# A change to a kernel

A Trainium2 kernel in Tile for eight cores. Each change is traced through the code before it is run; then its result is given, and at the end why.

## The inputs

From the reference program:

~~~python
kernel_name = 'mk_cond_seq_d2_seqx_r2_dd6e07'
~~~

The reference program's inputs, by name, type and shape, before any split over the cores:

~~~text
x: bfloat16 [8, 1024, 512]
cond_2048: bfloat16 [8, 1024]
mask_BxS_ff1: bfloat16 [8, 1024]
L0_cond_norm_w: bfloat16 [512]
L0_cond_norm_b: bfloat16 [512]
L0_cond_q_w: bfloat16 [512, 512]
L0_cond_q_b: bfloat16 [512]
L0_cond_k_w: bfloat16 [512, 512]
L0_cond_k_b: bfloat16 [512]
L0_cond_v_w: bfloat16 [512, 512]
L0_cond_v_b: bfloat16 [512]
L0_cond_emb_w: bfloat16 [1024, 1024]
L0_cond_emb_b: bfloat16 [1024]
L0_cond_sb_norm_w: bfloat16 [512]
L0_cond_sb_norm_b: bfloat16 [512]
L0_cond_out_w: bfloat16 [512, 512]
L0_cond_out_b: bfloat16 [512]
L1_cond_ln_g: bfloat16 [512]
L1_cond_ln_b: bfloat16 [512]
L1_cond_ada_w: bfloat16 [1536, 1024]
L1_cond_ada_b: bfloat16 [1536]
L1_cond_in_proj_w: bfloat16 [2048, 512]
L1_cond_conv_w: bfloat16 [1024, 4]
L1_cond_conv_b: bfloat16 [1024]
L1_cond_x_proj_w: bfloat16 [96, 1024]
L1_cond_dt_proj_w: bfloat16 [1024, 64]
L1_cond_dt_proj_b: bfloat16 [1024]
L1_cond_A_log: bfloat16 [1024, 16]
L1_cond_D_param: bfloat16 [1024]
L1_cond_out_proj_w: bfloat16 [512, 1024]
~~~

## The kernel

This version passes the check below. Parts that the changes do not touch are left out, as marked.

~~~python
import concourse.bass as bass
import concourse.tile as tile
from concourse import mybir
BF = mybir.dt.bfloat16
F32 = mybir.dt.float32
I32 = mybir.dt.int32
ALU = mybir.AluOpType
ACTF = mybir.ActivationFunctionType
AX = mybir.AxisListType
T = 1024
D = 512
H = 16
DI = 1024
N = 16
TB = 256
# ... lines 16 to 25 stand in the diff
        "x": (ax, None, None),
        "cond_2048": (ax, None),
        "mask_BxS_ff1": (ax, None),
    }
def kernel(tc, ins, outs):
    nc = tc.nc
    out_d = outs[0]
    V, S, G, PE, SY = nc.vector, nc.scalar, nc.gpsimd, nc.tensor, nc.sync
    from contextlib import ExitStack
    with ExitStack() as es:
        cp = es.enter_context(tc.sbuf_pool(name="const", bufs=1))
# ... lines 37 to 46 stand in the diff
        xs = su.tile([128, 8, D], BF, name="xs", bufs=1)
        x_r = ins["x"].rearrange("b (s p) d -> (b p) s d", p=128)
        for s in range(4):
            (SY if s % 2 == 0 else S).dma_start(out=xs[:, 2 * s:2 * s + 2, :], in_=x_r[:, 2 * s:2 * s + 2, :])
        vrow = su.tile([128, 2, 128], BF, name="vrow", bufs=1)
        V.memset(vrow[:].rearrange("p a c -> p (a c)"), 0.0)
        rows = {}
        def ld_rows(grp, items):
            r0 = 0
            for k, n in items:
                rows[k] = (grp, r0, n)
                if k in ("cond_2048", "mask_BxS_ff1"):
                    G.dma_start(out=vrow[r0:r0 + n, grp, :], in_=ins[k].rearrange("b (r c) -> (b r) c", c=128))
                elif k in ("L0_cond_q_b", "L0_cond_k_b"):
                    G.dma_start(out=vrow[r0:r0 + 5, grp, 0:96], in_=ins[k][0:480].rearrange("(r c) -> r c", c=96))
                    G.dma_start(out=vrow[r0 + 5:r0 + 6, grp, 0:32], in_=ins[k][480:512].rearrange("(r c) -> r c", c=32))
                else:
                    G.dma_start(out=vrow[r0:r0 + n, grp, :], in_=ins[k].rearrange("(r c) -> r c", c=128))
                r0 += n
            return r0
        NR0 = ld_rows(0, [("L0_cond_norm_w", 4), ("L0_cond_norm_b", 4), ("L0_cond_k_b", 6), ("L0_cond_q_b", 6),
                          ("mask_BxS_ff1", 8)])
        wk_ = su.tile([128, 4, D], BF, name="wk_", bufs=1)
        SY.dma_start(out=wk_[:], in_=ins["L0_cond_k_w"].rearrange("(k p) e -> p k e", p=128))
        wq_ = su.tile([128, 4, D], BF, name="wq_", bufs=1)
        S.dma_start(out=wq_[:], in_=ins["L0_cond_q_w"].rearrange("(k p) e -> p k e", p=128))
        mrow = su.tile([128, T], BF, name="mrow", bufs=1)
        S.dma_start(out=mrow[:], in_=ins["mask_BxS_ff1"].rearrange("b t -> (b t)").partition_broadcast(128))
        wv = su.tile([128, 4, D], BF, name="wv", bufs=1)
        SY.dma_start(out=wv[:], in_=ins["L0_cond_v_w"].rearrange("(k p) e -> p k e", p=128))
        ident = cp.tile([128, 128], BF, name="ident")
        V.memset(ident[:], 1.0)
        G.affine_select(out=ident[:], in_=ident[:], pattern=[[1, 128]], base=0, channel_multiplier=-1,
                        compare_op=ALU.is_equal, fill=0.0)
# ... lines 81 to 83 left out
        vbrow = su.tile([128, D], BF, name="vbrow", bufs=1)
        V.memset(vbrow[:], 0.0)
        SY.dma_start(out=vbrow[0:1, :], in_=ins["L0_cond_v_b"].rearrange("(o e) -> o e", o=1))
        NR1 = ld_rows(1, [("cond_2048", 8), ("L0_cond_sb_norm_w", 4), ("L0_cond_sb_norm_b", 4), ("L0_cond_emb_b", 8),
                          ("L1_cond_ln_g", 4), ("L1_cond_ln_b", 4), ("L1_cond_ada_b", 12), ("L1_cond_D_param", 8)])
        embw = su.tile([128, 8, DI], BF, name="embw", bufs=1)
        ew_r = ins["L0_cond_emb_w"].rearrange("(k p) e -> p k e", p=128)
        for c in range(2):
            SY.dma_start(out=embw[:, 4 * c:4 * c + 4, :], in_=ew_r[:, 4 * c:4 * c + 4, :])
        wo = cp.tile([128, 4, D], BF, name="wo")
        SY.dma_start(out=wo[:], in_=ins["L0_cond_out_w"].rearrange("(k p) e -> p k e", p=128))
        obrow = cp.tile([128, D], BF, name="obrow")
        V.memset(obrow[:], 0.0)
        SY.dma_start(out=obrow[0:1, :], in_=ins["L0_cond_out_b"].rearrange("(o e) -> o e", o=1))
        cbrow = cp.tile([128, DI], BF, name="cbrow")
        G.memset(cbrow[:], 0.0)
        SY.dma_start(out=cbrow[0:1, :], in_=ins["L1_cond_conv_b"].rearrange("(o e) -> o e", o=1))
        cw = cp.tile([128, 8, 4], BF, name="cw")
        SY.dma_start(out=cw[:], in_=ins["L1_cond_conv_w"].rearrange("(e p) k -> p e k", p=128))
        al = cp.tile([128, 8, N], BF, name="al")
        SY.dma_start(out=al[:], in_=ins["L1_cond_A_log"].rearrange("(e p) n -> p e n", p=128))
        cbc = su.tile([128, DI], BF, name="cbc", bufs=1)
        SY.dma_start(out=cbc[:], in_=ins["cond_2048"].rearrange("b t -> (b t)").partition_broadcast(128))
        def rstd_of(var_ap, n, name):
            v = at.tile([128, 8], F32, name=name + "_v", tag="rs_v")
            y = at.tile([128, 8], F32, name=name + "_y", tag="rs_y", bufs=4)
            t = at.tile([128, 8], F32, name=name + "_t", tag="rs_t")
            V.tensor_scalar(v[:, :n], var_ap, 1e-5, None, ALU.add)
            V.tensor_scalar(y[:, :n].bitcast(I32), v[:, :n].bitcast(I32), 1, None, ALU.arith_shift_right)
            V.tensor_scalar(y[:, :n].bitcast(I32), y[:, :n].bitcast(I32), -1.0, float(0x5F3759DF), ALU.mult, ALU.add)
            for _ in range(3):
                V.tensor_tensor(t[:, :n], y[:, :n], y[:, :n], ALU.mult)
                V.scalar_tensor_tensor(t[:, :n], t[:, :n], -0.5, v[:, :n], ALU.mult, ALU.mult)
                V.scalar_tensor_tensor(y[:, :n], t[:, :n], 1.5, y[:, :n], ALU.add, ALU.mult)
            return y
        st = su.tile([128, 8, 6], F32, name="st0", bufs=1)
        mv0 = su.tile([128, 8, 2], F32, name="mv0", bufs=1)
        xh = su.tile([128, 8, D], BF, name="xh", bufs=1)
        xT = su.tile([128, 4, T], BF, name="xT", bufs=1)
        for c in range(2):
            for s in range(4 * c, 4 * c + 4):
                V.bn_stats(st[:, s, :], xs[:, s, :])
                V.bn_aggr(mv0[:, s, :], st[:, s, :])
            rs0 = rstd_of(mv0[:, 4 * c:4 * c + 4, 1], 4, "ln0")
            for s in range(4 * c, 4 * c + 4):
                V.tensor_scalar(xh[:, s, :], xs[:, s, :], mv0[:, s, 0:1], rs0[:, s - 4 * c:s - 4 * c + 1],
                                ALU.subtract, ALU.mult)
# ... lines 131 to 140 left out
        for c in range(2):
            for k in range(4):
                pt = gen([128, 4, 128], BF, "xTp")
# ... lines 144 to 146 left out
                src = pt[:].rearrange("p s t -> p (s t)")
# ... lines 148 to 158 left out
        kT = cp.tile([98, 6, T], BF, name="kT")
        qT = cp.tile([96, 6, T], BF, name="qT")
        qz = cp.tile([98, H, TB], BF, name="qz")
# ... lines 162 to 169 left out
        cz = dr.tile([16, T], BF, name="cz", tag="cz", bufs=1)
        SY.dma_start(out=cz[:], in_=czs[:])
# ... lines 172 to 176 left out
        def qk_proj(t, half):
            m = 96 if t < 5 else 32
            for w, o, which in ((wk_, kT, 0), (wq_, qT, 1)):
                ps = gen([96, 512], F32, "qkp")
# ... lines 181 to 184 left out
                if which == 0:
                    S.activation(dst, ps[0:m, :], ACTF.Identity, bias=kb[0:m, t:t + 1])
                else:
                    V.tensor_scalar(dst, ps[0:m, :], qb[0:m, t:t + 1], None, ALU.add)
        va = cp.tile([128, 8, H, 33], BF, name="va")
        def v_proj(s):
            ps = gen([128, 512], F32, "vp")
            for k in range(4):
                PE.matmul(ps[:], xT[:, k, 128 * s:128 * s + 128], wv[:, k, :], start=(k == 0), stop=False)
            PE.matmul(ps[:], sel[:, 0:128], vbrow[:], start=False, stop=True)
            src = ps[:].rearrange("p (h c) -> p h c", c=32)
            if s % 2 == 0:
                V.tensor_scalar(va[:, s, :, 0:32], src, mv_[:, s:s + 1], None, ALU.mult)
            else:
                S.activation(va[:, s, :, 0:32], src, ACTF.Copy, scale=mv_[:, s:s + 1])
            G.tensor_copy(va[:, s, :, 32:33], mw[:, s:s + 1].unsqueeze(2).broadcast_to((128, H, 1)))
        sqp = gen([128, 2, 6, 8, 3], F32, "sqp")
        def norms(t):
            for w, o in ((0, qT), (1, kT)):
# ... lines 204 to 206 left out
                else:
                    S.activation(sq[:], o[0:96, t, :], ACTF.Square)
                for s in range(8):
                    PE.matmul(sqp[:, w, t, s, :], sq[:, 128 * s:128 * s + 128], blk3[:],
                              start=(t == 0 and w == 0 and s == 0), stop=True, skip_group_check=True)
# ... lines 212 to 220 left out
        mxp = gen([1, 2, 128], BF, "mxp")
        for w in range(2):
            PE.transpose(mxp[:, w, :], mx[:, w:w + 1], ident[:])
# ... lines 224 to 229 left out
        V.tensor_scalar(flagi[:], flag[:], -1.0, 1.0, ALU.mult, ALU.add)
# ... lines 231 to 238 left out
        def affine(name, wv_, bv_, sc, sh, half):
# ... lines 240 to 242 left out
            V.tensor_scalar(t1[:], sc, 1.0, None, ALU.add)
            V.tensor_tensor(a[:], wv_, t1[:], ALU.mult)
            V.tensor_tensor(b[:], bv_, t1[:], ALU.mult)
            V.tensor_tensor(b[:], b[:], sh, ALU.add)
# ... lines 247 to 249 left out
            return a, b
        cwf = cp.tile([128, 8, 4], F32, name="cwf")
        V.tensor_scalar(cwf[:], cw[:], 0.5, None, ALU.mult)
        cdg = cp.tile([128, 8, 4, 128], BF, name="cdg")
        ddg = cp.tile([128, 8, 128], BF, name="ddg")
        dpar = vec("L1_cond_D_param")
        for e in range(8):
            for k in range(4):
                G.tensor_scalar(cdg[:, e, k, :], ident[:], cwf[:, e, k:k + 1], 1.0, ALU.mult, ALU.mult)
            G.tensor_scalar(ddg[:, e, :], ident[:], dpar[:, e:e + 1], 1.0, ALU.mult, ALU.mult)
        nA = cp.tile([128, 8, N], F32, name="nA")
        S.activation(nA[:], al[:], ACTF.Exp)
        V.tensor_scalar(nA[:], nA[:], -1.0, None, ALU.mult)
        hl = cp.tile([128, 8, N], F32, name="hl")
        halo = cp.tile([128, 8, 3], BF, name="halo")
        G.memset(halo[:], 0.0)
        ybuf = {}
        nt_of = (6, 5, 5)
        def fill_q(t0):
# ... lines 269 to 306 stand in the diff
            V.tensor_scalar(mb[:], mrow[0:1, :], mmax[0:1, :], 1.0e6, ALU.subtract, ALU.mult)
            mbb = su.tile([1, T], BF, name="mbb", bufs=1)
            V.tensor_copy(mbb[:], mb[:])
            for t in range(6):
                SY.dma_start(out=kT[97:98, t, :], in_=mbb[:])
            V.memset(mw[:], 1.0)
            V.tensor_copy(mv_[:], vec("mask_BxS_ff1"))
            for s in range(8):
                v_proj(s)
            cm = su.tile([128, 8, 16], F32, name="cm", bufs=1)
            for i in range(NB):
                fill_q(i * TB)
                SY.dma_start(out=qz[96:97, :, :], in_=cz[:, i * TB:i * TB + TB].rearrange("(o h) t -> o h t", o=1))
                for s in range(NS):
                    for h in range(H):
                        m2 = su.tile([128, 2], F32, name="m2", tag="m2")
                        for half in range(2):
                            sp = gen([128, 512], F32, "smx")
                            PE.matmul(sp[:], qz[:, h, 128 * s:128 * s + 128], kT[:, h // 3, 512 * half:512 * half + 512],
                                      start=True, stop=True)
                            V.reduce_max(m2[:, half:half + 1], sp[:], AX.X)
                        V.tensor_tensor(cm[:, NS * i + s, h:h + 1], m2[:, 0:1], m2[:, 1:2], ALU.max)
            cmb = su.tile([128, 8, 16], BF, name="cmb", bufs=1)
            V.tensor_scalar(cmb[:], cm[:], -1.0, None, ALU.mult)
            for s in range(8):
                ct = gen([16, 128], BF, "ctp")
                PE.transpose(ct[:], cmb[:, s, :], ident[:])
                V.tensor_copy(czs[:, 128 * s:128 * s + 128], ct[:])
            SY.dma_start(out=cz[:], in_=czs[:])
        wip = cp.tile([128, 4, 2 * DI], BF, name="wip")
        wxp = cp.tile([128, 8, 96], BF, name="wxp")
        wdt = cp.tile([128, 8, 128], BF, name="wdt")
        wop = cp.tile([128, 8, D], BF, name="wop")
        adv = cp.tile([128, 12], F32, name="adv")
        ctb = su.tile([128, DI], BF, name="ctb", bufs=1)
        def p_cond():
            V.tensor_scalar(chalf[:], vec("cond_2048"), 0.5, None, ALU.mult)
            S.activation(cth[:], chalf[:], ACTF.Tanh)
            V.scalar_tensor_tensor(cb_[:], cth[:], 1.0, chalf[:], ALU.add, ALU.mult)
            S.activation(ctb[:], cbc[:], ACTF.Tanh, scale=0.5)
            V.scalar_tensor_tensor(ctb[:], ctb[:], 1.0, cbc[:], ALU.add, ALU.mult)
        def p_emb():
            eps_ = gen([128, 8], F32, "embps")
            for e in range(8):
                for k in range(8):
                    PE.matmul(eps_[:, e:e + 1], embw[:, k, 128 * e:128 * e + 128], cb_[:, k:k + 1],
                              start=(k == 0), stop=(k == 7))
            V.tensor_tensor(ev[:], eps_[:], vec("L0_cond_emb_b"), ALU.add)
            s0["ab"] = affine("s0", vec("L0_cond_sb_norm_w"), vec("L0_cond_sb_norm_b"), ev[:, 0:4], ev[:, 4:8], True)
        aws = {}
        def p_ada_ld(c):
            aw = su.tile([128, 2, DI], BF, name="aw", tag="aw", bufs=3)
            SY.dma_start(out=aw[:], in_=ins["L1_cond_ada_w"][256 * c:256 * c + 256, :].rearrange("(j p) c -> p j c", p=128))
            aws[c] = aw
        def p_ada(c, j):
            if j == 0:
                p_ada_ld(c)
            junk = su.tile([128, DI], BF, name="junk", bufs=1, tag="junk")
            e = 2 * c + j
            V.scalar_tensor_tensor(junk[:], aws[c][:, j, :], 0.5, ctb[:], ALU.mult, ALU.mult, accum_out=adv[:, e:e + 1])
            if e == 11:
                V.tensor_tensor(adv[:], adv[:], vec("L1_cond_ada_b"), ALU.add)
                s0["ab1"] = affine("s1", vec("L1_cond_ln_g"), vec("L1_cond_ln_b"), adv[:, 4:8], adv[:, 0:4], False)
        ipns = {}
        def p_wip(e):
            if e % 4 == 0:
                ipn = su.tile([128, 4, D], BF, name="ipn", tag="ipn", bufs=3)
                SY.dma_start(out=ipn[:], in_=ins["L1_cond_in_proj_w"][128 * e:128 * e + 512, :].rearrange(
                    "(j p) d -> p j d", p=128))
                ipns["t"] = ipn
            pt = gen([128, 4, 128], BF, "wtp")
            for k in range(4):
                PE.transpose(pt[:, k, :], ipns["t"][:, e % 4, 128 * k:128 * k + 128], ident[:])
            dst = wip[:, :, 128 * e:128 * e + 128]
            V.tensor_scalar(dst, pt[:], 1.0 if e < 8 else 0.5, None, ALU.mult)
        def p_small():
            nt = su.tile([96, DI], BF, name="xpn", bufs=1)
            SY.dma_start(out=nt[:], in_=ins["L1_cond_x_proj_w"][:, :])
            pt = gen([128, 8, 96], BF, "wtp2")
            for e in range(8):
                PE.transpose(pt[:, e, :], nt[:, 128 * e:128 * e + 128], ident[0:96, 0:96])
            V.tensor_copy(wxp[:], pt[:])
            nt = su.tile([128, 8, 128], BF, name="dtn", bufs=1)
            G.memset(nt[:].rearrange("p e r -> p (e r)"), 0.0)
            SY.dma_start(out=nt[:, :, 0:64], in_=ins["L1_cond_dt_proj_w"].rearrange("(e p) r -> p e r", p=128))
            SY.dma_start(out=nt[:, :, 96:97], in_=ins["L1_cond_dt_proj_b"].rearrange("(e p o) -> p e o", p=128, o=1))
            pt = gen([128, 8, 128], BF, "wtp3")
            for e in range(8):
                PE.transpose(pt[:, e, :], nt[:, e, :], ident[:])
            V.tensor_copy(wdt[:], pt[:])
            V.tensor_scalar(cbrow[:], cbrow[:], 0.5, None, ALU.mult)
        def p_wop(j):
            opn = su.tile([128, DI], BF, name="opn", tag="opn")
            SY.dma_start(out=opn[:], in_=ins["L1_cond_out_proj_w"][128 * j:128 * j + 128, :])
            V.tensor_scalar(opn[:], opn[:], adv[:, 8 + j:9 + j], None, ALU.mult)
            pt = gen([128, 8, 128], BF, "wtp4")
            for e in range(8):
                PE.transpose(pt[:, e, :], opn[:, 128 * e:128 * e + 128], ident[:])
            V.tensor_copy(wop[:, :, 128 * j:128 * j + 128], pt[:])
        prep = [p_cond, p_emb]
        prep += [lambda c=c, j=j: p_ada(c, j) for c in range(6) for j in range(2)]
# ... lines 408 to 418 stand in the diff
        s0a, s0b = s0["ab"]
        s1a, s1b = s0["ab1"]
# ... lines 421 to 629 stand in the diff
                        cc.wait_inc(recv, 16, acquire=[every[:]])
# ... lines 631 to 653 stand in the diff
~~~

## The check

Each version is built for the chip and then run in the instruction-level simulator with its race detector on. The run must end, and the outputs must be finite and agree with the reference within bounds. A version can fail by a data race, a semaphore race, a deadlock, NaN or inf, wrong values, a read of memory that it has not written, or a refusal by the build. The simulator fills memory that was never written with NaN and refuses most reads of bytes that still belong to an earlier tile. Tile gives a tile its slot at its first write; tiles of one tag take their slots in the order in which the code first writes them, while other ready work may be reordered; a deadlock over slots is found when the kernel is built.

## Change 1, to the kernel above

~~~diff
--- before.py
+++ after.py
@@ -16,10 +16,11 @@
 NB = T // TB
 NS = TB // 128
 NG = 4
-POOL_N = 16
 SAFE = 3600.0
-LEAD = 0.18
 BIG = 1.0e36
+DA_LEAD = 3
+CB = 5
+EV = 1
 def input_shard_spec():
     ax = ("core_a", "core_b", "hbm")
     return {
@@ -37,10 +38,14 @@
         at = es.enter_context(tc.sbuf_pool(name="attn", bufs=2))
         pS = es.enter_context(tc.tile_pool(name="pS", bufs=2, space=bass.MemoryType.PSUM))
         pB = es.enter_context(tc.tile_pool(name="pB", bufs=2, space=bass.MemoryType.PSUM))
-        pG = es.enter_context(tc.tile_pool(name="pG", bufs=4, space=bass.MemoryType.PSUM))
+        pY = es.enter_context(tc.tile_pool(name="pY", bufs=1, space=bass.MemoryType.PSUM))
+        pG = es.enter_context(tc.tile_pool(name="pG", bufs=2, space=bass.MemoryType.PSUM))
         dr = es.enter_context(tc.tile_pool(name="dram", bufs=2, space=bass.MemoryType.DRAM))
         def gen(shape, dt, name):
             return pG.tile(shape, dt, name=name, tag="gen")
+        def run(g):
+            for _ in g:
+                pass
         su_cm = tc.sbuf_pool(name="start", bufs=2)
         su = su_cm.__enter__()
         wk = su
@@ -269,38 +274,42 @@
             for a in range(3):
                 V.tensor_copy(qz[32 * a:32 * a + 32, a:a + 3 * nt_of[a] - 2:3, :],
                               qT[32 * a:32 * a + 32, 0:nt_of[a], t0:t0 + TB])
-        def attn_tasks(i, t0):
-            y = at.tile([128, NS, D], BF, name=f"y{i}", tag="y", bufs=2)
-            ybuf[i] = y
-            cur = {}
-            HG = 4
-            def prep():
-                fill_q(t0)
-                SY.dma_start(out=qz[96:97, :, :], in_=cz[:, t0:t0 + TB].rearrange("(o h) t -> o h t", o=1))
-            def unit(h, mg):
-                hh = h % HG
-                if hh == 0 and mg == 0:
-                    cur["ps"] = gen([128, NS, HG, 33], F32, "yps")
-                yp = cur["ps"]
-                sp = pS.tile([128, 2, TB], F32, name="sps", tag="S")
-                for g in range(2):
-                    m = 2 * mg + g
-                    PE.matmul(sp[:, g, :], kT[:, h // 3, 128 * m:128 * m + 128], qz[:, h, :], start=True, stop=True)
-                pe = at.tile([128, 2, TB], BF, name="pexp", tag="pexp", bufs=4)
-                S.activation(pe[:], sp[:], ACTF.Exp)
-                for g in range(2):
-                    m = 2 * mg + g
-                    for s in range(NS):
-                        PE.matmul(yp[:, s, hh, :], pe[:, g, 128 * s:128 * s + 128], va[:, m, h, :],
-                                  start=(hh == 0 and m == 0 and s == 0), stop=(m == 7), skip_group_check=True)
-                if hh == HG - 1 and mg == 3:
-                    h0 = h + 1 - HG
-                    rd = at.tile([128, NS, HG], F32, name="rden", tag="rden")
-                    V.reciprocal(rd[:], yp[:, :, :, 32])
-                    for s in range(NS):
-                        V.tensor_tensor(y[:, s, 32 * h0:32 * (h0 + HG)].rearrange("p (h c) -> p h c", c=32),
-                                        yp[:, s, :, 0:32], rd[:, s, :].unsqueeze(2).broadcast_to((128, HG, 32)), ALU.mult)
-            return [(0.5, prep)] + [(0.5, lambda h=h, mg=mg: unit(h, mg)) for h in range(H) for mg in range(4)]
+        HG = 7
+        def attn_prep(i):
+            ybuf[i] = at.tile([128, NS, D], BF, name=f"y{i}", tag="y", bufs=2)
+            fill_q(i * TB)
+            SY.dma_start(out=qz[96:97, :, :], in_=cz[:, i * TB:i * TB + TB].rearrange("(o h) t -> o h t", o=1))
+        cur = {}
+        def attn_unit(i, h, mg):
+            hh = h % HG
+            nh = min(HG, H - (h - hh))
+            sp = pS.tile([128, 2, TB], F32, name="sps", tag="S")
+            for g in range(2):
+                m = 2 * mg + g
+                PE.matmul(sp[:, g, :], kT[:, h // 3, 128 * m:128 * m + 128], qz[:, h, :], start=True, stop=True)
+            yield
+            pe = at.tile([128, 2, TB], BF, name="pexp", tag="pexp", bufs=4)
+            S.activation(pe[:], sp[:], ACTF.Exp)
+            yield
+            if hh == 0 and mg == 0:
+                cur["ps"] = pY.tile([128, NS, HG, 33], F32, name="yps", tag="yps")
+            yp = cur["ps"]
+            for g in range(2):
+                m = 2 * mg + g
+                for s in range(NS):
+                    PE.matmul(yp[:, s, hh, :], pe[:, g, 128 * s:128 * s + 128], va[:, m, h, :],
+                              start=(hh == 0 and m == 0 and s == 0), stop=(m == 7), skip_group_check=True)
+            if hh == nh - 1 and mg == 3:
+                h0 = h - hh
+                y = ybuf[i]
+                rd = at.tile([128, NS, HG], F32, name="rden", tag="rden")
+                V.reciprocal(rd[:, :, 0:nh], yp[:, :, 0:nh, 32])
+                for s in range(NS):
+                    V.tensor_tensor(y[:, s, 32 * h0:32 * (h0 + nh)].rearrange("p (h c) -> p h c", c=32),
+                                    yp[:, s, 0:nh, 0:32], rd[:, s, 0:nh].unsqueeze(2).broadcast_to((128, nh, 32)),
+                                    ALU.mult)
+        def attn_list(i):
+            return [(i, h, mg) for h in range(H) for mg in range(4)]
         fv = nc.values_load(flagi[0:1, 0:1], min_val=0, max_val=1)
         with tc.If(fv > 0):
             mb = su.tile([1, T], F32, name="mb", bufs=1)
@@ -408,11 +417,13 @@
         prep += [lambda e=e: p_wip(e) for e in range(16)]
         prep += [p_small]
         prep += [lambda j=j: p_wop(j) for j in range(4)]
-        a0t = attn_tasks(0, 0)
+        attn_prep(0)
+        units = attn_list(0)
         done = 0
-        for k, (_, f) in enumerate(a0t):
-            f()
-            want = len(prep) * (k + 1) // len(a0t)
+        for k, a in enumerate(units):
+            for _ in attn_unit(*a):
+                pass
+            want = len(prep) * (k + 1) // len(units)
             while done < want:
                 prep[done]()
                 done += 1
@@ -421,209 +432,282 @@
         B = {}
         su_cm.__exit__(None, None, None)
         wk = es.enter_context(tc.sbuf_pool(name="late", bufs=2, reuse_waits="tile"))
-        def front_tasks(i, t0):
-            q = {}
-            def layer_norm(src, name):
-                stt = wk.tile([128, NS, 6], F32, name="st", tag="st")
-                mv = wk.tile([128, NS, 2], F32, name="mv", tag="mv")
-                for s in range(NS):
-                    V.bn_stats(stt[:, s, :], src[:, s, :])
-                    V.bn_aggr(mv[:, s, :], stt[:, s, :])
-                rs = rstd_of(mv[:, :, 1], NS, name)
-                yn = wk.tile([128, NS, D], BF, name="yn", tag="yn", bufs=1)
-                for s in range(NS):
-                    V.tensor_scalar(yn[:, s, :], src[:, s, :], mv[:, s, 0:1], rs[:, s:s + 1], ALU.subtract, ALU.mult)
-                return yn
-            def l0a():
-                q["yn"] = layer_norm(ybuf[i], "lnb")
-                q["hT"] = wk.tile([128, 4, TB], BF, name="hT", tag="hT")
-                x1 = wk.tile([128, NS, D], BF, name="x1", tag="x1")
-                SY.dma_start(out=x1[:], in_=x_r[:, NS * i:NS * i + NS, :])
-                B[i] = dict(x1=x1, u={}, z={})
+        def layer_norm(src, name):
+            stt = wk.tile([128, NS, 6], F32, name="st", tag="st")
+            mv = wk.tile([128, NS, 2], F32, name="mv", tag="mv")
+            for s in range(NS):
+                V.bn_stats(stt[:, s, :], src[:, s, :])
+                V.bn_aggr(mv[:, s, :], stt[:, s, :])
+            rs = rstd_of(mv[:, :, 1], NS, name)
+            yn = wk.tile([128, NS, D], BF, name="yn", tag="yn", bufs=1)
+            for s in range(NS):
+                V.tensor_scalar(yn[:, s, :], src[:, s, :], mv[:, s, 0:1], rs[:, s:s + 1], ALU.subtract, ALU.mult)
+            return yn
+        def together(gens):
+            live = list(gens)
+            while live:
+                for g in list(live):
+                    try:
+                        next(g)
+                    except StopIteration:
+                        live.remove(g)
+                if live:
+                    yield
+        def staggered(gens, gap):
+            todo, live, n = list(gens), [], 0
+            while todo or live:
+                for g in list(live):
+                    try:
+                        next(g)
+                    except StopIteration:
+                        live.remove(g)
+                if todo and n % gap == 0:
+                    g = todo.pop(0)
+                    try:
+                        next(g)
+                        live.append(g)
+                    except StopIteration:
+                        pass
+                n += 1
+                if todo or live:
+                    yield
+        def tr4(src, k, name):
+            pt = gen([128, NS, 128], BF, name)
+            for s in range(NS):
+                PE.transpose(pt[:, s, :], src[:, s, 128 * k:128 * k + 128], ident[:])
+            return pt[:].rearrange("p s t -> p (s t)")
+        def front(i):
+            b = B[i] = dict(u={}, z={})
+            x1 = b["x1"] = wk.tile([128, NS, D], BF, name="x1", tag="x1", bufs=3)
+            SY.dma_start(out=x1[:], in_=x_r[:, NS * i:NS * i + NS, :])
+            yn = layer_norm(ybuf[i], "lnb")
+            hT = wk.tile([128, 4, TB], BF, name="hT", tag="hT")
+            yield
             def l0t(k):
-                pt = gen([128, NS, 128], BF, "ynp")
-                for s in range(NS):
-                    PE.transpose(pt[:, s, :], q["yn"][:, s, 128 * k:128 * k + 128], ident[:])
+                ptf = tr4(yn, k, "ynp")
+                yield
                 xh_ = wk.tile([128, TB], BF, name="xh_", tag="xh_")
                 th = wk.tile([128, TB], BF, name="th", tag="th")
-                ptf = pt[:].rearrange("p s t -> p (s t)")
                 S.activation(th[:], ptf, ACTF.Tanh, bias=s0b[:, k:k + 1], scale=s0a[:, k:k + 1])
                 V.tensor_scalar(xh_[:], ptf, s0a[:, k:k + 1], s0b[:, k:k + 1], ALU.mult, ALU.add)
-                V.scalar_tensor_tensor(q["hT"][:, k, :], th[:], 1.0, xh_[:], ALU.add, ALU.mult)
+                yield
+                V.scalar_tensor_tensor(hT[:, k, :], th[:], 1.0, xh_[:], ALU.add, ALU.mult)
+            yield from staggered([l0t(k) for k in range(4)], 1)
+            yield
             def l0b(s):
-                x1 = B[i]["x1"]
                 ps = gen([128, D], F32, "ops")
                 for k in range(4):
-                    PE.matmul(ps[:], q["hT"][:, k, 128 * s:128 * s + 128], wo[:, k, :], start=(k == 0), stop=False)
+                    PE.matmul(ps[:], hT[:, k, 128 * s:128 * s + 128], wo[:, k, :], start=(k == 0), stop=False)
                 PE.matmul(ps[:], sel[:, 0:128], obrow[:], start=False, stop=True)
+                yield
                 V.tensor_tensor(x1[:, s, :], ps[:], x1[:, s, :], ALU.add)
-            def l1a():
-                q["xn"] = layer_norm(B[i]["x1"], "lnc")
-                q["xnT"] = wk.tile([128, 4, TB], BF, name="xnT", tag="hT")
+            yield from staggered([l0b(s) for s in range(NS)], 1)
+            xn = layer_norm(x1, "lnc")
+            xnT = wk.tile([128, 4, TB], BF, name="xnT", tag="hT")
+            yield
             def l1t(k):
-                pt = gen([128, NS, 128], BF, "xnp")
-                for s in range(NS):
-                    PE.transpose(pt[:, s, :], q["xn"][:, s, 128 * k:128 * k + 128], ident[:])
-                S.activation(q["xnT"][:, k, :], pt[:].rearrange("p s t -> p (s t)"), ACTF.Identity,
-                             bias=s1b[:, k:k + 1], scale=s1a[:, k:k + 1])
-            def inx(e0):
-                u = B[i]["u"]
-                xin = wk.tile([128, 2, TB + 3], BF, name="xin", tag="xin")
-                ps = gen([128, 2, TB], F32, "ips")
+                ptf = tr4(xn, k, "xnp")
+                yield
+                S.activation(xnT[:, k, :], ptf, ACTF.Identity, bias=s1b[:, k:k + 1], scale=s1a[:, k:k + 1])
+            yield from staggered([l1t(k) for k in range(4)], 1)
+            yield
+            def inproj(ps, e0):
                 for g in range(2):
                     e = e0 + g
                     for k in range(4):
-                        PE.matmul(ps[:, g, :], wip[:, k, 128 * e:128 * e + 128], q["xnT"][:, k, :],
+                        PE.matmul(ps[:, g, :], wip[:, k, 128 * e:128 * e + 128], xnT[:, k, :],
                                   start=(k == 0), stop=(k == 3))
+            def inx(e0):
+                xin = wk.tile([128, 2, TB + 3], BF, name="xin", tag="xin")
+                ps = gen([128, 2, TB], F32, "ips")
+                inproj(ps, e0)
                 G.tensor_copy(xin[:, :, 0:3], halo[:, e0:e0 + 2, :])
+                yield
                 S.copy(xin[:, :, 3:TB + 3], ps[:])
-                G.tensor_copy(halo[:, e0:e0 + 2, :], xin[:, :, TB:TB + 3])
+                yield
+                if i + 1 < NB:
+                    G.tensor_copy(halo[:, e0:e0 + 2, :], xin[:, :, TB:TB + 3])
                 pc = gen([128, 2, TB], F32, "cps")
                 for g in range(2):
                     e = e0 + g
                     for k in range(4):
                         PE.matmul(pc[:, g, :], cdg[:, e, k, :], xin[:, g, k:k + TB], start=(k == 0), stop=False)
                     PE.matmul(pc[:, g, :], cbrow[:, 128 * e:128 * e + 128], sel[:], start=False, stop=True)
+                yield
                 th = wk.tile([128, 2, TB], BF, name="thu", tag="thu")
                 S.activation(th[:], pc[:], ACTF.Tanh)
+                yield
                 ut = wk.tile([128, 2, TB], BF, name="u", tag="u", bufs=6)
                 V.scalar_tensor_tensor(ut[:], th[:], 1.0, pc[:], ALU.add, ALU.mult)
                 for g in range(2):
-                    u[e0 + g] = ut[:, g, :]
+                    b["u"][e0 + g] = ut[:, g, :]
+            yield from staggered([inx(e) for e in range(0, 8, 2)], 3)
+            yield
+            ps = gen([96, TB], F32, "xdp")
+            for e in range(8):
+                PE.matmul(ps[:], wxp[:, e, :], b["u"][e], start=(e == 0), stop=(e == 7))
+            xd = wk.tile([128, TB], BF, name="xd", tag="xd")
+            G.memset(xd[96:128, :], 1.0)
+            yield
+            V.tensor_copy(xd[0:96, :], ps[:])
+            cd = dr.tile([16, TB], BF, name="cd", tag="cd", bufs=4)
+            SY.dma_start(out=cd[:], in_=xd[80:96, :])
+            yield
+            b["C"] = []
+            for g in range(N // NG):
+                Cb = wk.tile([128, NG, TB], BF, name="Cb", tag="Cb", bufs=CB)
+                SY.dma_start(out=Cb[:].rearrange("p n t -> p (n t)"),
+                             in_=cd[NG * g:NG * g + NG, :].rearrange("n t -> (n t)").partition_broadcast(128))
+                b["C"].append(Cb)
+            def bdiag():
+                bp = gen([128, NS, 128], BF, "btp")
+                for s in range(NS):
+                    PE.transpose(bp[:, s, :], xd[:, 128 * s:128 * s + 128], ident[:])
+                yield
+                Bt = wk.tile([128, NS, 16], BF, name="Bt", tag="Bt")
+                V.tensor_copy(Bt[:], bp[:, :, 64:80])
+                yield
+                b["dB"] = {}
+                for g in range(N // NG):
+                    for s in range(NS):
+                        dB = wk.tile([128, NG, 128], BF, name="dB", tag="dB", bufs=8 * NS)
+                        G.affine_select(out=dB[:], in_=Bt[:, s, NG * g:NG * g + NG].unsqueeze(2).broadcast_to((128, NG, 128)),
+                                        pattern=[[0, NG], [1, 128]], base=0, channel_multiplier=-1,
+                                        compare_op=ALU.is_equal, fill=0.0)
+                        b["dB"][g, s] = dB
+                        yield
+            def dtchain():
+                zr = wk.tile([128, 8, TB], BF, name="zr", tag="zr", bufs=1)
+                def dtp(e0):
+                    ps = gen([128, 2, TB], F32, "dtp")
+                    for g in range(2):
+                        PE.matmul(ps[:, g, :], wdt[:, e0 + g, :], xd[:], start=True, stop=True)
+                    yield
+                    S.copy(zr[:, e0:e0 + 2, :], ps[:])
+                yield from staggered([dtp(e) for e in range(0, 8, 2)], 1)
+                yield
+                dt_ = b["dt"] = wk.tile([128, 8, TB], BF, name="dt_", tag="dt_")
+                zf = zr[:].rearrange("p e t -> p (e t)")
+                df = dt_[:].rearrange("p e t -> p (e t)")
+                V.tensor_scalar(df, zf, 40.0, None, ALU.min)
+                yield
+                S.activation(df, df, ACTF.Exp)
+                yield
+                S.activation(df, df, ACTF.Ln, bias=1.0)
+                yield
+                yield
+                V.tensor_tensor(df, df, zf, ALU.max)
+                yield
+                du = wk.tile([128, 8, TB], BF, name="du", tag="zr", bufs=1)
+                if i > 0:
+                    a0 = b["a0"] = wk.tile([128, 8, N], F32, name="a0", tag="a0")
+                    G.tensor_tensor(a0[:], nA[:], dt_[:, :, 0:1].broadcast_to((128, 8, N)), ALU.mult)
+                for e in range(8):
+                    G.tensor_tensor(du[:, e, :], dt_[:, e, :], b["u"][e], ALU.mult)
+                    if e % 2 == 1:
+                        yield
+                    if e == 1 and i > 0:
+                        S.activation(a0[:], a0[:], ACTF.Exp)
+                G.memset(dt_[:, :, 0:1], BIG)
+                yield
+                b["dT"] = wk.tile([128, NS, DI], BF, name="dT", tag="dT")
+                def dtt(s):
+                    pt = gen([128, 8, 128], BF, "dup")
+                    for e in range(8):
+                        PE.transpose(pt[:, e, :], du[:, e, 128 * s:128 * s + 128], ident[:])
+                    yield
+                    V.tensor_copy(b["dT"][:, s, :], pt[:].rearrange("p e t -> p (e t)"))
+                yield from staggered([dtt(s) for s in range(NS)], 1)
             def inz(e0):
                 ps = gen([128, 2, TB], F32, "zps")
-                for g in range(2):
-                    e = 8 + e0 + g
-                    for k in range(4):
-                        PE.matmul(ps[:, g, :], wip[:, k, 128 * e:128 * e + 128], q["xnT"][:, k, :],
-                                  start=(k == 0), stop=(k == 3))
+                inproj(ps, 8 + e0)
+                yield
                 th = wk.tile([128, 2, TB], BF, name="thz", tag="thu")
                 S.activation(th[:], ps[:], ACTF.Tanh)
+                yield
                 zt = wk.tile([128, 2, TB], BF, name="z", tag="z", bufs=6)
                 V.scalar_tensor_tensor(zt[:], th[:], 1.0, ps[:], ALU.add, ALU.mult)
                 for g in range(2):
-                    B[i]["z"][e0 + g] = zt[:, g, :]
-            def xdbl():
-                u = B[i]["u"]
-                ps = gen([96, TB], F32, "xdp")
-                for e in range(8):
-                    PE.matmul(ps[:], wxp[:, e, :], u[e], start=(e == 0), stop=(e == 7))
-                xd = wk.tile([128, TB], BF, name="xd", tag="xd")
-                G.memset(xd[96:128, :], 1.0)
-                V.tensor_copy(xd[0:96, :], ps[:])
-                q["xd"] = xd
-                cd = dr.tile([16, TB], BF, name="cd", tag="cd")
-                SY.dma_start(out=cd[:], in_=xd[80:96, :])
-                B[i]["C"] = []
-                for g in range(N // NG):
-                    Cb = wk.tile([128, NG, TB], BF, name="Cb", tag="Cb", bufs=5)
-                    SY.dma_start(out=Cb[:].rearrange("p n t -> p (n t)"),
-                                 in_=cd[NG * g:NG * g + NG, :].rearrange("n t -> (n t)").partition_broadcast(128))
-                    B[i]["C"].append(Cb)
-                bp = gen([128, NS, 128], BF, "btp")
-                for s in range(NS):
-                    PE.transpose(bp[:, s, :], xd[:, 128 * s:128 * s + 128], ident[:])
-                Bt = wk.tile([128, NS, 16], BF, name="Bt", tag="Bt")
-                V.tensor_copy(Bt[:], bp[:, :, 64:80])
-                B[i]["dB"] = {}
-                for g in range(N // NG):
-                    for s in range(NS):
-                        dB = wk.tile([128, NG, 128], BF, name="dB", tag="dB", bufs=4 * NS + 3)
-                        G.affine_select(out=dB[:], in_=Bt[:, s, NG * g:NG * g + NG].unsqueeze(2).broadcast_to((128, NG, 128)),
-                                        pattern=[[0, NG], [1, 128]], base=0, channel_multiplier=-1,
-                                        compare_op=ALU.is_equal, fill=0.0)
-                        B[i]["dB"][g, s] = dB
-            def dtp(e0):
-                if e0 == 0:
-                    q["zr"] = wk.tile([128, 8, TB], BF, name="zr", tag="zr", bufs=1)
-                ps = gen([128, 2, TB], F32, "dtp")
-                for g in range(2):
-                    PE.matmul(ps[:, g, :], wdt[:, e0 + g, :], q["xd"][:], start=True, stop=True)
-                S.copy(q["zr"][:, e0:e0 + 2, :], ps[:])
-            def dtf():
-                dt_ = wk.tile([128, 8, TB], BF, name="dt_", tag="dt_")
-                zf = q["zr"][:].rearrange("p e t -> p (e t)")
-                df = dt_[:].rearrange("p e t -> p (e t)")
-                V.tensor_scalar(df, zf, 40.0, None, ALU.min)
-                S.activation(df, df, ACTF.Exp)
-                S.activation(df, df, ACTF.Ln, bias=1.0)
-                V.tensor_tensor(df, df, zf, ALU.max)
-                B[i]["dt"] = dt_
-                q["du"] = wk.tile([128, 8, TB], BF, name="du", tag="zr", bufs=1)
-                for e in range(8):
-                    G.tensor_tensor(q["du"][:, e, :], dt_[:, e, :], B[i]["u"][e], ALU.mult)
-                if i > 0:
-                    a0 = wk.tile([128, 8, N], F32, name="a0", tag="a0")
-                    G.tensor_tensor(a0[:], nA[:], dt_[:, :, 0:1].broadcast_to((128, 8, N)), ALU.mult)
-                    S.activation(a0[:], a0[:], ACTF.Exp)
-                    B[i]["a0"] = a0
-                G.memset(dt_[:, :, 0:1], BIG)
-            def dtt(s):
-                if s == 0:
-                    B[i]["dT"] = wk.tile([128, NS, DI], BF, name="dT", tag="dT")
-                pt = gen([128, 8, 128], BF, "dup")
-                for e in range(8):
-                    PE.transpose(pt[:, e, :], q["du"][:, e, 128 * s:128 * s + 128], ident[:])
-                V.tensor_copy(B[i]["dT"][:, s, :], pt[:].rearrange("p e t -> p (e t)"))
-            ts = [(2.0, l0a)] + [(0.6, lambda k=k: l0t(k)) for k in range(4)] + [(1.2, lambda s=s: l0b(s)) for s in range(NS)]
-            ts += [(2.0, l1a)] + [(0.5, lambda k=k: l1t(k)) for k in range(4)]
-            ts += [(2.0, lambda e=e: inx(e)) for e in range(0, 8, 2)]
-            ts += [(3.0, xdbl)] + [(0.7, lambda e=e: dtp(e)) for e in range(0, 8, 2)] + [(5.0, dtf)]
-            ts += [(1.0, lambda s=s: dtt(s)) for s in range(NS)]
-            ts += [(1.2, lambda e=e: inz(e)) for e in range(0, 8, 2)]
-            return ts
-        def scan(i, j, g):
-            b = B[i]
+                    b["z"][e0 + g] = zt[:, g, :]
+            def zchain():
+                for _ in range(4):
+                    yield
+                yield from staggered([inz(e) for e in range(0, 8, 2)], 3)
+            yield from together([dtchain(), bdiag(), zchain()])
+        NP = 64
+        def where(p):
+            i, r = divmod(p, NP)
+            j, r = divmod(r, 8)
+            return i, j, r // 2, 2 * (r % 2)
+        st_ = {}
+        def sc_c(i, j):
+            if i > 0:
+                c = st_["c", i, j] = wk.tile([128, N], BF, name="c", tag="c", bufs=3)
+                G.tensor_tensor(c[:], B[i]["a0"][:, j, :], hl[:, j, :], ALU.mult)
+        def sc_dA(p):
+            i, j, g, n0 = where(p)
+            dA = st_["dA", p] = wk.tile([128, 2, TB], F32, name="dA", tag="dA", bufs=DA_LEAD + 1)
+            for n in range(2):
+                nn = NG * g + n0 + n
+                S.activation(dA[:, n, :], B[i]["dt"][:, j, :], ACTF.Exp, scale=nA[:, j, nn:nn + 1])
+        def sc_b(p):
+            i, j, g, n0 = where(p)
+            bp = st_["b", p] = pB.tile([128, 2, TB], F32, name="bps", tag="b")
+            for s in range(NS):
+                for n in range(2):
+                    PE.matmul(bp[:, n, 128 * s:128 * s + 128], B[i]["dT"][:, s, 128 * j:128 * j + 128],
+                              B[i]["dB"][g, s][:, n0 + n, :], start=(s == 0 and n == 0), stop=(i == 0),
+                              skip_group_check=True)
+            if i > 0:
+                nn = NG * g + n0
+                PE.matmul(bp[:, :, 0], ident[:], st_["c", i, j][:, nn:nn + 2], start=False, stop=True,
+                          skip_group_check=True)
+        def sc_scan(p):
+            i, j, g, n0 = where(p)
+            if n0 == 0:
+                st_["h", i, j, g] = wk.tile([128, NG, TB], BF, name="h", tag="h", bufs=5)
+            h = st_["h", i, j, g]
+            V.tensor_tensor_scan(h[:, n0:n0 + 2, :].rearrange("p n t -> p (n t)"),
+                                 st_.pop(("dA", p))[:].rearrange("p n t -> p (n t)"),
+                                 st_.pop(("b", p))[:].rearrange("p n t -> p (n t)"), 0.0, ALU.mult, ALU.add)
+            if n0 == 2:
+                lo = NG * g
+                if i + 1 < NB:
+                    G.tensor_copy(hl[:, j, lo:lo + NG].unsqueeze(2), h[:, :, TB - 1:TB])
+                G.tensor_tensor(h[:], h[:], B[i]["C"][g][:], ALU.mult)
+        def sc_y(p):
+            i, j, g, n0 = where(p)
+            if n0 != 2:
+                return
             if g == 0:
-                b["yp"] = gen([128, TB], F32, "ysum")
-                PE.matmul(b["yp"][:], ddg[:, j, :], b["u"][j], start=True, stop=False)
-                if i > 0:
-                    b["c"] = wk.tile([128, N], BF, name="c", tag="c", bufs=3)
-                    G.tensor_tensor(b["c"][:], b["a0"][:, j, :], hl[:, j, :], ALU.mult)
-            yp = b["yp"]
-            h = wk.tile([128, NG, TB], BF, name="h", tag="h", bufs=5)
-            for n0 in range(0, NG, 2):
-                nn = NG * g + n0
-                dA = wk.tile([128, 2, TB], F32, name="dA", tag="dA", bufs=4)
-                for n in range(2):
-                    S.activation(dA[:, n, :], b["dt"][:, j, :], ACTF.Exp, scale=nA[:, j, nn + n:nn + n + 1])
-                bp = pB.tile([128, 2, TB], F32, name="bps", tag="b")
-                for s in range(NS):
-                    for n in range(2):
-                        PE.matmul(bp[:, n, 128 * s:128 * s + 128], b["dT"][:, s, 128 * j:128 * j + 128],
-                                  b["dB"][g, s][:, n0 + n, :], start=(s == 0 and n == 0), stop=(i == 0),
-                                  skip_group_check=True)
-                if i > 0:
-                    PE.matmul(bp[:, :, 0], ident[:], b["c"][:, nn:nn + 2], start=False, stop=True,
-                              skip_group_check=True)
-                V.tensor_tensor_scan(h[:, n0:n0 + 2, :].rearrange("p n t -> p (n t)"),
-                                     dA[:].rearrange("p n t -> p (n t)"), bp[:].rearrange("p n t -> p (n t)"),
-                                     0.0, ALU.mult, ALU.add)
-            lo = NG * g
-            if i + 1 < NB:
-                G.tensor_copy(hl[:, j, lo:lo + NG].unsqueeze(2), h[:, :, TB - 1:TB])
-            kp = max(0, min(NG, POOL_N - lo))
-            if kp > 0:
-                G.tensor_tensor(h[:, 0:kp, :], h[:, 0:kp, :], b["C"][g][:, 0:kp, :], ALU.mult)
-            if kp < NG:
-                V.tensor_tensor(h[:, kp:NG, :], h[:, kp:NG, :], b["C"][g][:, kp:NG, :], ALU.mult)
+                st_["y"] = pY.tile([128, TB], F32, name="ysum", tag="ysum")
+                PE.matmul(st_["y"][:], ddg[:, j, :], B[i]["u"][j], start=True, stop=False)
+            h = st_.pop(("h", i, j, g))
             for n in range(NG):
-                PE.matmul(yp[:], ident[:], h[:, n, :], start=False, stop=(lo + n == N - 1))
-            if g == N // NG - 1:
-                if j == 0:
-                    b["yz"] = wk.tile([128, 8, TB], BF, name="yz", tag="yz", bufs=1)
-                V.tensor_tensor(b["yz"][:, j, :], yp[:], b["z"][j], ALU.mult)
+                PE.matmul(st_["y"][:], ident[:], h[:, n, :], start=False, stop=(NG * g + n == N - 1))
+        def sc_yz(p):
+            i, j, g, n0 = where(p)
+            if n0 != 2 or g != N // NG - 1:
+                return
+            if j == 0:
+                B[i]["yz"] = wk.tile([128, 8, TB], BF, name="yz", tag="yz", bufs=1)
+            V.tensor_tensor(B[i]["yz"][:, j, :], st_["y"][:], B[i]["z"][j], ALU.mult)
         def outp(i):
             b = B[i]
+            mines = []
             for s in range(NS):
                 mine = wk.tile([128, D], BF, name="mine", tag="mine")
                 ps = gen([128, D], F32, "fps")
                 for e in range(8):
                     PE.matmul(ps[:], b["yz"][:, e, 128 * s:128 * s + 128], wop[:, e, :], start=(e == 0), stop=(e == 7))
+                yield
                 V.tensor_tensor(mine[:], ps[:], b["x1"][:, s, :], ALU.add)
+                mines.append(mine)
+            yield
+            for s in range(NS):
                 for c in range(2):
-                    every = wk.tile([128, 8, 256], BF, name="every", tag="every", bufs=1)
-                    mc = mine[:, 256 * c:256 * c + 256]
+                    every = wk.tile([128, 8, 256], BF, name="every", tag="every", bufs=EV)
+                    mc = mines[s][:, 256 * c:256 * c + 256]
                     with tc.collective(replica_groups=[list(range(8))], shared_outs=[every[:]], sems=1) as cc:
                         (recv,) = cc.sems
                         cc.remote_dma_broadcast_einops(every[:], mc, remote_sem=recv, repeat="R p f -> S p R f")
@@ -631,23 +715,68 @@
                     t0 = TB * i + 128 * s
                     o = out_d[:, t0:t0 + 128, 256 * c:256 * c + 256].rearrange("r p d -> p r d")
                     SY.dma_start(out=o, in_=every[:])
-        for _, f in front_tasks(0, 0):
-            f()
-        bg = []
-        for i in range(1, NB):
-            ts = attn_tasks(i, i * TB) + front_tasks(i, i * TB)
-            tot = sum(c for c, _ in ts)
-            acc = 0.0
-            for c, f in ts:
-                bg.append((i - 1 - LEAD + acc / tot, f))
-                acc += c
-        pos = 0
-        steps = 8 * (N // NG)
-        for i in range(NB):
-            for k in range(steps):
-                now = i + k / steps
-                while pos < len(bg) and bg[pos][0] <= now:
-                    bg[pos][1]()
-                    pos += 1
-                scan(i, k // (N // NG), k % (N // NG))
-            outp(i)
+                    for _ in range(8 if i + 1 < NB else 0):
+                        yield
+        def chain(*gens):
+            for g in gens:
+                yield from g
+                yield
+        def attn_run(i, start, rate):
+            attn_prep(i)
+            yield
+            todo, live, acc = attn_list(i), [], 0.0
+            while todo or live:
+                for g in list(live):
+                    try:
+                        next(g)
+                    except StopIteration:
+                        live.remove(g)
+                acc += rate
+                while todo and acc >= 1.0:
+                    acc -= 1.0
+                    g = attn_unit(*todo.pop(0))
+                    next(g)
+                    live.append(g)
+                yield
+        def idle(n):
+            for _ in range(n):
+                yield
+        ET = mybir.EngineType
+        with tc.manual_schedule(engines={ET.PE, ET.Activation, ET.DVE, ET.Pool, ET.SP}):
+            run(together([front(0), attn_run(1, 0, 1.3)]))
+            bgs = []
+            def advance():
+                for g in list(bgs):
+                    try:
+                        next(g)
+                    except StopIteration:
+                        bgs.remove(g)
+            total = NB * NP
+            for p in range(DA_LEAD):
+                sc_dA(p)
+            sc_b(0)
+            for p in range(total + 6):
+                i, r = divmod(p, NP)
+                if r == 0 and p < total:
+                    if i > 0:
+                        bgs.append(chain(idle(6), outp(i - 1)))
+                    if i + 1 < NB:
+                        bgs.append(front(i + 1))
+                    if i + 2 < NB:
+                        bgs.append(attn_run(i + 2, 0, 1.1))
+                if (p + 4) % 8 == 0 and p + 4 < total:
+                    sc_c((p + 4) // NP, (p + 4) % NP // 8)
+                if p + DA_LEAD < total:
+                    sc_dA(p + DA_LEAD)
+                if p + 1 < total:
+                    sc_b(p + 1)
+                if p < total:
+                    sc_scan(p)
+                if p - 3 >= 0 and p - 3 < total:
+                    sc_y(p - 3)
+                if p - 4 >= 0 and p - 4 < total:
+                    sc_yz(p - 4)
+                advance()
+            while bgs:
+                advance()
+            run(outp(NB - 1))
~~~

### Trace

1. The diff, hunk by hunk.
- Constants: `POOL_N` and `LEAD` go. `DA_LEAD = 3`, `CB = 5`, `EV = 1` arrive.
- Pools: `pY` (bufs=1) is new and `pG` falls from 4 to 2. `run` is added.
- Attention: tasks become the generator `attn_unit`, `HG` goes from 4 to 7, and `yps` moves to `pY`.
- Block 0: `attn_prep(0)` plus 64 units interleaved with `prep`.
- Late part: `front`, `together`, `staggered`, the `sc_*` stages; `x1` bufs 3, `dB` bufs 16, `cd` bufs 4; all `h*C` products stay on Pool.
- Driver: `outp` and `attn_run` as generators, everything inside `manual_schedule` over five engines.

2. PSUM. `pS` takes 2 banks, `pB` 2, `pY` 2 (tags `yps`, `ysum`), `pG` 2: 8 of 8. `yps` is 2·7·33·4 = 1848 bytes, inside one 2048-byte bank. `[128, 8, 128]` BF is exactly 2048 bytes. It fits.

3. Head groups. h=0..6 and 7..13 give nh=7. For h=14,15, `nh = min(HG, H - (h - hh))` is 2, and the end test `hh == nh - 1` fires at h=15. `rd` is written and read on 0:nh only. The one start at hh=0, m=0, s=0 clears the bank's bits, so the other columns overwrite at first touch, as the Trainium skill's PSUM page states for `first_mm` on one group per bank. Third stages run in unit order because `live` is FIFO, so `cur["ps"]` changes at the right unit. The next `yps` waits for V reads traced before it.

4. Do two `gen` slots suffice in setup? `sqp` holds one while `qkp` rotates through the other; each `qkp` and each `vp` is read before the next in the printed code. Lines 212 to 229 are partly left out, so a third live tile there cannot be excluded from the print.

5. `gen` in `front`. `l0t` with gap 1: step 1 reads pt0 before pt1 is written. `inx` with gap 3: at n=3, cps0 and ips1 are live; at n=4 both get their last reader; at n=5 cps1 is written. Two at most. In the joint phase, step 0 has dtp0 and btp; step 1 copies dtp0 before dtp1 is written, then reads btp. `inz` starts at step 4, when dtp3 is copied. `outp` adds one tile at r=7 and r=8, where `front` is still in its gap-1 stages with one tile. No third live tile appears.

6. Does `front(i+1)` finish in time? Yields: 1, then 5+1 for `l0t`, 2+1 for `l0b`, 4+1 for `l1t`, 13+1 for `inx`, 2 around `xd`: 31. The joint phase adds 17 (dtchain: 4+1+1+1+1+1+1+4+1+2), so 48, done at the 49th call, r=48. First needs: `sc_c` at r=60 for a0, `sc_dA` at r=61 for dt, `sc_b` at r=63 for dT and dB. All names exist by then.

7. Attention for block i+2: one prep call, then floor(1.1k) reaches 64 at k=59, with two more steps for the last unit. It ends at r=61, before `front(i+2)` reads `ybuf` at the next r=0. In the opening, rate 1.3 starts at most two units per step, and their exps are traced before the next starts, so two `S` slots serve.

8. Scan pipeline. At p, dA p..p+3 are four tiles in four slots. bps p and p+1 are two in two, and `sc_b(p+1)` reuses the slot scanned at p-1. h: at iteration 2q+4 three tiles are live of five. `ysum`: j ends with `sc_yz` at iteration 8j+11 and the next `sc_y` with g=0 runs at 8j+12, so `st_["y"]` is not replaced too soon. For c: j is written at 8j-4 and read by `sc_b` from 8j-1 to 8j+6; three slots hold.

9. State. `sc_c(1, 0)` at iteration 60 reads `hl[:, 0, :]`, written by block 0's scans. Block 1's overwrite comes later on Pool. The a0 product and all `du` products come before `G.memset(dt_[:, :, 0:1], BIG)`. dA at t=0 is therefore 0, which resets the flattened scan between n.

10. u and z with six slots, four tiles per block. The third `ut` of the next front comes at r=25 and needs j=0,1 used (`sc_y` at r=12). The fourth comes at r=28 and needs j=3's ddg matmul, issued at r=28 just before `advance()`. That closes with nothing to spare. z: the third at r=43 needs yz j=1 (r=19), the fourth at r=46 needs j=3 (r=35).

11. yz has one slot. `outp(i-1)` starts at r=7 after `idle(6)` and one chain yield, while the last `sc_yz` of i-1 is at r=3. Its matmuls are at r=7 and 8, and the new yz is first written at r=11. x1 needs i-1, i, i+1: three slots. dB is 8 per block, 16 slots.

12. Cb has five slots and four live. At r=31 the first new load goes; the second waits for C(i)[0], last read on Pool at r=57. SP is in order, so it stands from r=31. What sits behind it? The `cd` write is before it, and qz and x1 loads were at r=0. Besides the other two `Cb` loads, only the fourth output DMA, traced at r=34, is behind it. The third `every` was drained by an SP DMA at r=26, ahead of the stall. If a part of the fourth collective that Pool waits for were issued on SP, Pool would never reach r=57. The printed `cc` lines name no engine and the Trainium skill does not say. The drain DMA itself is needed only by the next `outp`.

13. SBUF per partition. Late pool: about 109,000 bytes (dB 16384, Cb 10240, h 10240, dt_, dT and dA 8192 each, x1, u, z 6144 each, the rest smaller). Printed const tiles: about 88,700. attn: about 8,600. Sum about 206,300 of about 212,800; the start pool, whose bytes the late pool reuses, is about 2,300 larger than the late pool, leaving near 4.2 KB for unseen const tiles such as `sel` and the vector columns. The late pool's growth is about 7 KiB. It is tight, yet likely to fit.

14. Operands. Pool touches only SBUF in the new lines, among others `h`, `C`, `hl`, `xin`, `Bt`, `du`. PSUM is read by V and S, with at most one PSUM tensor per V instruction (`ps` with `x1`, `yps` with `rd`, `bps` with `dA`). `xd` rows 96..127 are memset and 0..95 copied before the full-height transposes.

15. Weighing. No wrong index or missing write was found. Remaining risks are a deadlock through the SP stall of step 12, a refusal for space, and a third `gen` tile in unseen setup lines. The riskiest access is the fourth `ut` at r=28, closed by `sc_y(p - 3)` standing before `advance()`. The forecast is a pass.

Verdict before the run: it passes the check (chance of passing: 70 in 100).

### Result

The version passed the check.

## Why change 1 passed

A near version deadlocked:

~~~text
concourse.bass_interp.DeadlockException: Deadlock detected!
Tile yz_5934 (needed by I-5935, InstTensorTensor from kernel.py::694) is waiting for a slot of tag 'yz' (without tag= or offset=, a tile's tag is its name) of pool 'late' (bufs=1); all of that tag's slots are held by yz_4101.
Tile ysum_5964 (needed by I-5965, InstMatmult from kernel.py::684) is waiting for a slot of tag 'ysum' (without tag= or offset=, a tile's tag is its name) of pool 'pY' (bufs=1); all of that tag's slots are held by ysum_5695.
[cut]
~~~

From that version to this one:

~~~diff
--- before.py
+++ after.py
@@ -695,4 +695,5 @@
         def outp(i):
             b = B[i]
+            mines = []
             for s in range(NS):
                 mine = wk.tile([128, D], BF, name="mine", tag="mine")
@@ -702,9 +703,10 @@
                 yield
                 V.tensor_tensor(mine[:], ps[:], b["x1"][:, s, :], ALU.add)
-                yield
-                yield
+                mines.append(mine)
+            yield
+            for s in range(NS):
                 for c in range(2):
                     every = wk.tile([128, 8, 256], BF, name="every", tag="every", bufs=EV)
-                    mc = mine[:, 256 * c:256 * c + 256]
+                    mc = mines[s][:, 256 * c:256 * c + 256]
                     with tc.collective(replica_groups=[list(range(8))], shared_outs=[every[:]], sems=1) as cc:
                         (recv,) = cc.sems
~~~

The place most easily broken is `yz`, a tag with `bufs=1` inside `manual_schedule`. `idle(6)` and one chain yield start `outp(i - 1)` at r=7. The next block's first `yz` write is `sc_yz` at r=11.

Here the `s` loop only multiplies, yields, adds `x1` and appends to `mines`. Both groups of `fps` matmuls that read the old `yz` are therefore traced at r=7 and r=8, and the sends follow from r=10.

In the near version the sends sat inside that loop: one yield after the matmul, two after the add, then eight after each of two chunks. By recount, the `s=1` matmuls fell at r=26. The new `yz` write at r=11 needed the slot that those later matmuls still had to read. PE, in its fixed order, had to pass a `ysum` matmul first, and that waited for the old `ysum`, which the blocked multiply reads.

The message names both waits: `yz_5934` behind `yz_4101`, and `ysum_5964` behind `ysum_5695`. The printed part does not name the late reader, but the code does: only the `fps` matmuls of `outp` read a finished `yz`, and the `s=0` group at r=7 stands before the blocked `ysum` matmul of r=12 in PE's order, which leaves the `s=1` group. The rule is from the code and the message: a single slot is refilled only after the old tile's last reader, and manual order lets no later matmul overtake.

Two `mine` slots hold both results until sent. The simulator pass settles nothing about the chip.

The trace in hindsight. Step 11 decided it: matmuls at r=7 and 8, new `yz` at r=11, the same margin the near version lost. Step 8 covers the `ysum` half of that cycle. Recounted and correct: 31 and 48 yields in `front`, the fourth `ut` at r=28, attention ending at r=61, sends at r=10, 18, 26 and 34. 

Step 15 ranked the fourth `ut` at r=28 as riskiest; the near run shows `yz` was the place that had broken.

The result settles three doubts for this build: the SP stall of step 12 makes no deadlock, the space of step 13 suffices, and the unseen setup lines in step 4 need no third `gen` slot. Steps 4, 12 and 13 rested partly on left-out lines or unprinted builder behaviour.

To carry over. When output work is spread over yields under a manual schedule, count the iteration of the last read of each `bufs=1` tile and check that it is traced before the next tile's first write on that tag.
